# A change to a kernel

A Trainium2 kernel in raw Bass. Each change is traced through the code before it is run; then its result is given, and at the end why.

## The inputs

The reference program's inputs, by name, type and shape:

~~~text
x: float32 [128, 32, 512]
cond_128: float32 [128, 128]
fside_S_0: float32 [32]
L0_cond_W0: float32 [128, 128]
L0_cond_b0: float32 [128]
L0_cond_W1: float32 [128, 128]
L0_cond_b1: float32 [128]
L0_cond_W2: float32 [128, 8]
L0_cond_b2: float32 [8]
L0_cond_weight: float32 [8, 32, 32, 1]
L0_cond_bias_k: float32 [8, 32]
L0_attn_Wq: float32 [512, 512]
L0_attn_Wk: float32 [512, 128]
L0_attn_Wv: float32 [512, 128]
L0_attn_Wo: float32 [512, 512]
L0_cond2_weight: float32 [32, 8, 9]
L0_cond2_c_weight: float32 [32, 128]
L0_ffn_base_W: float32 [512, 512]
L0_ffn_base_b: float32 [512]
L0_ffn_router_W: float32 [15, 512]
L0_ffn_router_b: float32 [15]
L0_ffn_A: float32 [8, 16, 512]
L0_ffn_B: float32 [8, 512, 16]
L0_ffn_expert_map: int32 [15]
~~~

## The kernel

This version passes the check below. Parts that the changes do not touch are left out, as marked.

~~~python
from contextlib import ExitStack
import numpy as np
import concourse.bass as bass
from concourse import mybir
F32 = mybir.dt.float32
F32R = mybir.dt.float32r
BF16 = mybir.dt.bfloat16
I32 = mybir.dt.int32
ALU = mybir.AluOpType
ACT = mybir.ActivationFunctionType
AX = mybir.AxisListType
P = 128
B = 128
S = 32
D = 512
NB = P // S
G = B // NB
HD = 16
HALF = HD // 2
NKV = 8
NQ = 4
HK = NKV // 2
KC = D // P
PH = 4
TAPS = 9
PAD = 4
SHIFTS = 3
CG = 8
NE = 8
RANK = 16
NR = 2 * NE - 1
NAR = 144
BASE6 = 3 * P
LORA_SCALE = 2.0
NCOND = 8
VW = HD + 1
MASKED = -1e30
C_ID = 0
# ... lines 39 to 61 left out
def live(u):
    return not isinstance(u, int) or 0 <= u < G
def peeled(t, n):
    return isinstance(t, int) and t == n
def wait(eng, sem, count):
    if not isinstance(count, int) or count > 0:
        eng.wait_ge(sem, count)
def build(nc, x, cond, fside, cW0, cb0, cW1, cb1, cW2, cb2, cweight, cbias, Wq, Wk, Wv, Wo,
          convw, convc, baseW, baseb, routerW, routerb, loraA, loraB, emap, const, out):
    with ExitStack() as ctx:
# ... lines 72 to 76 left out
        ident = cst[:, C_ID:C_ID + P]
# ... lines 78 to 89 left out
        lora_hi = sb("lora_hi", [P, D], F32R)
        lora_lo = sb("lora_lo", [P, D], F32R)
        mixw = sb("mixw", [P, G, NB, S])
        mixb = sb("mixb", [P, B * S])
        convb = sb("convb", [P, B * S])
# ... lines 95 to 108 left out
        prT = raw[:, 2048:3072].rearrange("p (k n) -> p k n", k=NKV)
        raw2 = sb("raw2", [P, 4 * D])
        rawo = raw2[:, :].rearrange("p (g n) -> p g n", g=NQ)
        on = raw2[:, 0:D].rearrange("p (b n) -> p b n", b=NB)
# ... lines 113 to 115 left out
        raw3 = sb("raw3", [P, 4 * D])
        rawbase = raw3[:, :].rearrange("p (j n) -> p j n", j=PH)
        zs = raw3[:, 0:D]
        aggS = convb[:, 0:S * S].rearrange("p (i o) -> p i o", i=S)
        cwI = convb[0:NCOND, S * S:2 * S * S].rearrange("k (i o) -> k i o", i=S)
# ... lines 121 to 147 left out
        attT = sb("attT", [NCOND, P])
# ... lines 149 to 153 left out
        xm = sb("xm", [P, D])
        xr = sb("xr", [P, D])
        ys = sb("ys", [P, D])
# ... lines 157 to 166 left out
        oT_hi = sb("oT_hi", [P, NQ, NB, S], F32R)
        oT_lo = sb("oT_lo", [P, NQ, NB, S], F32R)
        x1ph = sb("x1ph", [P, NB, P + 2])
        z_hi = sb("z_hi", [P, PH, P], F32R)
        z_lo = sb("z_lo", [P, PH, P], F32R)
        arS = sb("arS", [P, NAR])
# ... lines 173 to 183 left out
        hw = sb("hw", [P, NE, RANK])
        hwT_hi = sb("hwT_hi", [P, P], F32R)
        hwT_lo = sb("hwT_lo", [P, P], F32R)
# ... lines 187 to 190 left out
        ps = ctx.enter_context(nc.psum_tensor("ps", [P, 8, 512], F32))
# ... lines 192 to 195 left out
        mixb_in2, wq_lo_pool, pads_sb, q_ps = sem("mixb_in2"), sem("wq_lo_pool"), sem("pads_sb"), sem("q_ps")
# ... lines 197 to 199 left out
        ctx_ps, ctx_sb, aggb_ps, aggb_sb = sem("ctx_ps"), sem("ctx_sb"), sem("aggb_ps"), sem("aggb_sb")
        ctx_dram, aggb_dram, mixb_in, convb_in = sem("ctx_dram"), sem("aggb_dram"), sem("mixb_in"), sem("convb_in")
        cwI_sb, cvR_sb, cv_ps, cv_sb = sem("cwI_sb"), sem("cvR_sb"), sem("cv_ps"), sem("cv_sb")
        warm_sb, aggw_ps, aggw_act, aggw_dve = sem("warm_sb"), sem("aggw_ps"), sem("aggw_act"), sem("aggw_dve")
# ... lines 204 to 207 left out
        baseT_ps, arT_ps, loraT_ps = sem("baseT_ps"), sem("arT_ps"), sem("loraT_ps")
        base_hi_sb, base_lo_sb = sem("base_hi_sb"), sem("base_lo_sb")
        ar_hi_sb, ar_lo_sb, lora_hi_sb, lora_lo_sb = sem("ar_hi_sb"), sem("ar_lo_sb"), sem("lora_hi_sb"), sem("lora_lo_sb")
        wqkv_hi_sb, wqkv_lo_sb, wo_hi_sb, wo_lo_sb = sem("wqkv_hi_sb"), sem("wqkv_lo_sb"), sem("wo_hi_sb"), sem("wo_lo_sb")
        emapF_sb, prep_sb = sem("emapF_sb"), sem("prep_sb")
        xm_in, xr_in, out_st = sem("xm_in"), sem("xr_in"), sem("out_st")
        ph_act, ph_dve = sem("ph_act"), sem("ph_dve")
        y_ps, ys_sb, y_hi_sb, y_lo_sb = sem("y_ps"), sem("ys_sb"), sem("y_hi_sb"), sem("y_lo_sb")
        qkv_ps, rope_t, qk_sb, vm_sb = sem("qkv_ps"), sem("rope_t"), sem("qk_sb"), sem("vm_sb")
        qT_ps, qT_sb, kT_sb = sem("qT_ps"), sem("qT_sb"), sem("kT_sb")
        s_ps, mx_sb, sx_sb, p_sb = sem("s_ps"), sem("mx_sb"), sem("sx_sb"), sem("p_sb")
        pT_ps, pT_sb, o_ps, rz_sb, on_sb = sem("pT_ps"), sem("pT_sb"), sem("o_ps"), sem("rz_sb"), sem("on_sb")
        oT_ps, oT_hi_sb, oT_lo_sb = sem("oT_ps"), sem("oT_hi_sb"), sem("oT_lo_sb")
        wo_ps, x1_sb, x1b_sb = sem("wo_ps"), sem("x1_sb"), sem("x1b_sb")
        z_ps, zs_sb, z_hi_sb, z_lo_sb = sem("z_ps"), sem("zs_sb"), sem("z_hi_sb"), sem("z_lo_sb")
        ar_ps, ar_sb, lg_sb, top_sb, lgs_sb = sem("ar_ps"), sem("ar_sb"), sem("lg_sb"), sem("top_sb"), sem("lgs_sb")
        ex_sb, top2_sb, rest_sb, sel_sb, selE_sb = sem("ex_sb"), sem("top2_sb"), sem("rest_sb"), sem("sel_sb"), sem("selE_sb")
        we_sb, hw_sb, hwT_ps, hwT_hi_sb, hwT_lo_sb = sem("we_sb"), sem("hw_sb"), sem("hwT_ps"), sem("hwT_hi_sb"), sem("hwT_lo_sb")
        ffn_ps, last_sb, out_sb = sem("ffn_ps"), sem("last_sb"), sem("out_sb")
# ... lines 227 to 237 left out
        def by_phase(copy, phases):
            for j in phases:
                for b in range(NB):
                    last = copy(x1ph[S * j:S * (j + 1), b, 1:P + 1], x1[S * b:S * (b + 1), j, :])
# ... lines 242 to 244 left out
        def _(sp):
# ... lines 246 to 285 left out
            sp.dma_start(mixw_dram[4 * NB:B, :, :], aggS[4 * NB:B, :, :]).then_inc(mixw_out, 16)
            sp.wait_ge(ctx_sb, 1)
# ... lines 288 to 294 left out
            sp.dma_start(convb[:, :], convb_dram.rearrange("b s -> (b s)").partition_broadcast(P)).then_inc(convb_in, 16)
            def steps(t):
                if live(t - 1):
                    wait(sp, x1_sb, t - 1)
                    sp.dma_start(xr[:, :], group(x_g, t - 1)).then_inc(xr_in, 16)
                if live(t - 3):
                    wait(sp, out_sb, t - 2)
                    sp.dma_start(group(out_g, t - 3), outS).then_inc(out_st, 16)
                if live(t + 1) and live(t + 2) and not peeled(t, -1):
                    wait(sp, y_ps, t + 2)
                    sp.dma_start(xm[:, :], group(x_g, t + 2)).then_inc(xm_in, 16)
# ... lines 306 to 313 left out
        def _(pe):
            mm = nc.tensor.matmul
            def product(dst, left, right):
                n = 0
                for c in range(len(left)):
                    (lh, ll), (rh, rl) = left[c], right[c]
                    for a, b in ((lh, rh), (lh, rl), (ll, rh)):
                        last = mm(dst, a, b, start=(n == 0), stop=(n == 3 * len(left) - 1))
# ... lines 322 to 325 left out
            nc.tensor.transpose(ps[:, 0, 0:P], condS[:, :], ident).then_inc(cT_ps, 1)
            pe.wait_ge(cT_sb, 1)
            pe.wait_ge(ld["cW0"], 16)
            mm(ps[:, 1, 0:P], cW0S[:, :], condT[:, :], start=True, stop=True).then_inc(h1_ps, 1)
            pe.wait_ge(ld["cW1"], 16)
            pe.wait_ge(h1_sb, 1)
            mm(ps[:, 1, 0:P], cW1S[:, :], h1[:, :], start=True, stop=True).then_inc(h2_ps, 1)
            pe.wait_ge(cwB_sb, 1)
            for h in range(2):
                last = mm(ps[:, 6, h * P:(h + 1) * P], cwB[:, h, :, :].rearrange("p b i -> p (b i)"), ident,
                          start=True, stop=True)
            last.then_inc(cwR_ps, 1)
            pe.wait_ge(ld["cW2"], 16)
            pe.wait_ge(h2_sb, 1)
            mm(ps[:, 1, 0:NCOND], h2r, cW2S[:, :], start=True, stop=True)
            mm(ps[:, 1, NCOND:2 * NCOND], h2[:, :], cW2S[:, :], start=True, stop=True).then_inc(lg_ps, 1)
# ... lines 342 to 344 left out
            mm(ps[:, 7, 0:S], condT[:, :], ccT[:, :], start=True, stop=True).then_inc(ctx_ps, 1)
            pe.wait_ge(att_sb, 1)
            nc.tensor.transpose(ps[0:NCOND, 0, 0:P], att, ident).then_inc(attT_ps, 1)
            pe.wait_ge(attT_sb, 1)
            pe.wait_ge(ld["cbias"], 16)
            mm(ps[:, 2, 0:S], attT[:, :], cbiasS[:, :], start=True, stop=True).then_inc(aggb_ps, 1)
            pe.wait_ge(biasR_sb, 1)
            pe.wait_ge(ones_sb, 1)
# ... lines 353 to 364 stand in the diff
                                               cst[0:S, C_ID:C_ID + S])
                last.then_inc(cv_ps, 1)
            def prepare_base(phases):
                pe.wait_ge(ld["base"], 16)
                pe.wait_ge(cv_sb, 1)
                for j in phases:
                    if j >= 2:
                        pe.wait_ge(base_lo_sb, j - 1)
                    for jo in range(PH):
                        last = nc.tensor.transpose(ps[:, 6 + j % 2, jo * P:(jo + 1) * P],
                                                   rawbase[:, jo, :].rearrange("o (p j) -> o j p", j=PH)[:, j, :],
                                                   ident)
                    last.then_inc(baseT_ps, 1)
            def prepare_ar():
# ... lines 379 to 387 stand in the diff
                                               cst[0:NR, C_ID:C_ID + NR])
                    if j % 2:
                        last.then_inc(arT_ps, 1)
            def prepare_lora():
                pe.wait_ge(ld["B"], 16 * PH)
                for j in range(PH):
                    last = nc.tensor.transpose(ps[:, 6, j * P:(j + 1) * P],
                                               rawB[:, j, :, :].rearrange("p e r -> p (e r)"), ident)
# ... lines 396 to 404 stand in the diff
            def queries(t):
                pe.wait_ge(y_hi_sb, t + 1)
                pe.wait_ge(y_lo_sb, t + 1)
                y = [(y_hi[:, c * P:(c + 1) * P], y_lo[:, c * P:(c + 1) * P]) for c in range(KC)]
                if peeled(t, 0):
                    pe.wait_ge(wqkv_hi_sb, KC)
                    pe.wait_ge(wqkv_lo_sb, 2)
                    pe.wait_ge(wq_lo_pool, 2)
# ... lines 413 to 421 stand in the diff
                    pe.wait_ge(wq_lo_pool, 3)
                product(ps[:, 1, 0:2 * P], y,
                        [(wqkv_hi[:, c, D:D + 2 * P], wqkv_lo[:, c, D:D + 2 * P]) for c in range(KC)]
                        ).then_inc(qkv_ps, 1)
            def lora(u):
                pe.wait_ge(hwT_hi_sb, u + 1)
                pe.wait_ge(hwT_lo_sb, u + 1)
                for n, (a, b) in enumerate(((hwT_hi, lora_hi), (hwT_hi, lora_lo), (hwT_lo, lora_hi))):
                    mm(ps[:, 6, 0:BASE6], a[:, :], b[:, 0:BASE6], start=False, stop=(n == 2))
                    last = mm(ps[:, 5, 0:P], a[:, :], b[:, BASE6:D], start=(n == 0), stop=(n == 2))
                last.then_inc(ffn_ps, 1)
            def project(u):
                pe.wait_ge(oT_hi_sb, u + 1)
                pe.wait_ge(oT_lo_sb, u + 1)
                o = [tuple(w[:, g, :, :].rearrange("p b q -> p (b q)") for w in (oT_hi, oT_lo)) for g in range(NQ)]
                product(ps[:, 4, :], o, [(wo_hi[:, g, :], wo_lo[:, g, :]) for g in range(NQ)]).then_inc(wo_ps, 1)
            def transpose_qk(t):
                pe.wait_ge(qk_sb, t + 1)
# ... lines 440 to 452 stand in the diff
                pe.wait_ge(vm_sb, t + 1)
                for h in range(2):
                    mm(ps[:, h, :], ident16[:, :], causal16[:, :], start=True, stop=False)
                for b in range(NB):
                    for h in range(2):
                        rows = slice(h * P // 2, (h + 1) * P // 2)
                        last = mm(ps[:, h, b * P:(b + 1) * P], qT[rows, b, :, :].rearrange("p g q -> p (g q)"),
                                  kT[rows, b, :, :].rearrange("p k m -> p (k m)"), start=False, stop=(b == NB - 1))
                        if b == NB - 1:
                            last.then_inc(s_ps, 1)
# ... lines 463 to 469 stand in the diff
                                  convW[:, s, :, :], start=(s == 0), stop=(s == SHIFTS - 1))
                last.then_inc(z_ps, 1)
            def transpose_p(t):
                pe.wait_ge(p_sb, 2 * (t + 1))
                for k in range(NKV):
                    last = nc.tensor.transpose(ps[:, 2 + k // 4, (k % 4) * P:(k % 4 + 1) * P], pr[:, k * P:(k + 1) * P], ident)
                    if k % 4 == 3:
# ... lines 477 to 483 stand in the diff
                    last = mm(ps[:, 4 + k // 4, (k % 4) * NB * VW:(k % 4 + 1) * NB * VW], prT[:, k, :],
                              vm[:, k, :, :].rearrange("p b c -> p (b c)"), start=True, stop=True)
                    if k % 4 == 3:
# ... lines 487 to 509 stand in the diff
                    pe.wait_ge(wo_hi_sb, NQ)
                    pe.wait_ge(wo_lo_sb, NQ)
                if live(t - 1):
                    project(t - 1)
# ... lines 514 to 534 stand in the diff
                    pe.wait_ge(mixw_in2, 16 * NB)
                if peeled(t, 2):
                    pe.wait_ge(mixw_in, 16 * NB)
                if live(t + 1):
# ... lines 539 to 554 stand in the diff
            act.dma_start(cW1S[:, :], cW1).then_inc(ld["cW1"], 16)
            act.dma_start(cb1S[:, :], cb1.rearrange("(p a) -> p a", a=1)).then_inc(ld["cb1"], 16)
            act.dma_start(cW2S[:, :], cW2).then_inc(ld["cW2"], 16)
# ... lines 558 to 560 left out
            def copy(dst, src):
                return nc.scalar.activation(dst, src, ACT.Copy)
# ... lines 563 to 569 left out
            nc.scalar.activation(h2r.rearrange("p (b i) -> p b i", b=NB), ps[:, 1, 0:NB].unsqueeze(2).broadcast_to([P, NB, S]),
# ... lines 571 to 576 left out
            for c in range(KC):
                act.wait_ge(ld[f"wq{c}"], 16)
                copy(wqkv_hi[:, c, 0:D].rearrange("p (g k d) -> p g k d", g=NQ, k=NKV),
                     rawq[:, c, :].rearrange("p (k g d) -> p g k d", k=NKV, g=NQ)).then_inc(wqkv_hi_sb, 1)
            def prepare_kv():
                act.wait_ge(ld["wkv"], 32)
# ... lines 583 to 589 stand in the diff
                    copy(wo_hi[:, g, :].rearrange("p (j n) -> p j n", j=PH),
                         rawo[:, g, :].rearrange("p (n j) -> p j n", j=PH)).then_inc(wo_hi_sb, 1)
            def prepare_base(phases):
                for j in phases:
                    act.wait_ge(baseT_ps, j + 1)
                    copy(base_hi[:, j, :], ps[:, 6 + j % 2, :]).then_inc(base_hi_sb, 1)
            def prepare_lora():
                act.wait_ge(loraT_ps, 1)
                copy(lora_hi[:, :], ps[:, 6, :]).then_inc(lora_hi_sb, 1)
            def prepare_ar():
                for h in range(2):
# ... lines 601 to 654 stand in the diff
            nc.gpsimd.memset(mixw[:, :, :, :], 0.0).then_inc(mixw_zero, 1)
            pool.wait_ge(ld["cw"], 16)
            nc.gpsimd.tensor_copy(cwI, cwS[:, :, :].rearrange("k o i -> k i o")).then_inc(cwI_sb, 1)
# ... lines 658 to 661 left out
            for c in (1, 3):
                pool.wait_ge(ld[f"wq{c}"], 16)
                pool.wait_ge(wqkv_hi_sb, c + 1)
                nc.gpsimd.tensor_tensor(wqkv_lo[:, c, 0:D].rearrange("p (g k d) -> p g k d", g=NQ, k=NKV),
                                        rawq[:, c, :].rearrange("p (k g d) -> p g k d", k=NKV, g=NQ),
                                        wqkv_hi[:, c, 0:D].rearrange("p (g k d) -> p g k d", g=NQ, k=NKV).bitcast(F32),
                                        ALU.subtract).then_inc(wq_lo_pool, 1)
            pool.wait_ge(ld["wkv"], 32)
            pool.wait_ge(wqkv_hi_sb, KC + 1)
            nc.gpsimd.tensor_tensor(wqkv_lo[:, :, D:D + 2 * P], rawkv, wqkv_hi[:, :, D:D + 2 * P].bitcast(F32),
                                    ALU.subtract).then_inc(wq_lo_pool, 1)
            nc.gpsimd.memset(x1ph[:, :, :], 0.0)
            nc.gpsimd.memset(ar_hi[:, :, P + NR:NAR].bitcast(F32), 0.0)
            nc.gpsimd.memset(ar_lo[:, :, P + NR:NAR].bitcast(F32), 0.0)
            nc.gpsimd.memset(convW[:, :, :, :], 0.0).then_inc(pads_sb, 1)
            def prepare_wo():
                for g in range(NQ):
                    pool.wait_ge(wo_hi_sb, g + 1)
                    nc.gpsimd.tensor_tensor(wo_lo[:, g, :].rearrange("p (j n) -> p j n", j=PH),
                                            rawo[:, g, :].rearrange("p (n j) -> p j n", j=PH),
                                            wo_hi[:, g, :].rearrange("p (j n) -> p j n", j=PH).bitcast(F32),
# ... lines 683 to 688 stand in the diff
                    nc.gpsimd.tensor_tensor(x1b, x1, basebB[:, :].rearrange("p (n j) -> p j n", j=PH),
                                            ALU.add).then_inc(x1b_sb, 1)
                if live(t + 1) and not peeled(t, -1):
                    pool.wait_ge(y_hi_sb, t + 2)
                    nc.gpsimd.tensor_tensor(y_lo[:, :], ys[:, :], y_hi[:, :].bitcast(F32),
# ... lines 694 to 705 stand in the diff
            v = nc.vector
            def minus(dst, value, hi):
                return v.tensor_tensor(dst, value, hi.bitcast(F32), ALU.subtract)
# ... lines 709 to 711 left out
            v.tensor_copy(ident16[:, :], ident)
            v.tensor_copy(causal16[:, :].rearrange("p (k m) -> p k m", m=S),
                          cst[:, C_CAUSAL:C_CAUSAL + S].unsqueeze(1).broadcast_to([P, D // S, S]))
            v.tensor_copy(vm[:, :, :, HD], seqmask.unsqueeze(1).broadcast_to([P, NKV, NB]))
            dve.wait_ge(ld["cwL"], 16)
            v.tensor_copy(cwB, cwL.unsqueeze(2).broadcast_to([P, 2, NB, S])).then_inc(cwB_sb, 1)
            dve.wait_ge(ld["convw"], 16)
            v.tensor_copy(cvR, cvS[:, :].rearrange("o (i k) -> o k i", i=CG).unsqueeze(2).broadcast_to([S, TAPS, P // CG, CG])
# ... lines 720 to 724 left out
            v.tensor_tensor(ctxb[:, :], ps[:, 7, 0:S], fsideB[:, :], ALU.add).then_inc(ctx_sb, 1)
            dve.wait_ge(lg_ps, 1)
            dve.wait_ge(ld["cb2"], 16)
            v.tensor_tensor(att2[:, :, :], ps[:, 1, 0:2 * NCOND].rearrange("p (a k) -> p a k", a=2),
                            cb2B[:, :].unsqueeze(1).broadcast_to([P, 2, NCOND]), ALU.add).then_inc(aZ, 1)
# ... lines 730 to 733 left out
            v.tensor_tensor(weighed, ps[:, 6, 0:S * NCOND].rearrange("p (k o) -> p k o", k=NCOND),
                            attE2[:, 0, :].unsqueeze(2).broadcast_to([P, NCOND, S]), ALU.mult).then_inc(weighed_sb, 1)
# ... lines 736 to 739 left out
            v.tensor_reduce(mix0, weighed.rearrange("p k o -> p o k"), AX.X, ALU.add).then_inc(mix0_sb, 1)
# ... lines 741 to 744 left out
            v.scalar_tensor_tensor(mixw[:, 0, :, :], mix0.unsqueeze(1).broadcast_to([P, NB, S]), attR2[:, 0:1],
                                   seqmask.unsqueeze(2).broadcast_to([P, NB, S]), ALU.mult, ALU.mult).then_inc(mixw0_sb, 1)
            dve.wait_ge(attT_ps, 1)
            v.tensor_copy(attT[:, :], ps[0:NCOND, 0, 0:P]).then_inc(attT_sb, 1)
            dve.wait_ge(attT_sb, 1)
            v.tensor_tensor(biasR.rearrange("k (b o) -> k b o", b=NB), attT[:, 0:NB].unsqueeze(2).broadcast_to([NCOND, NB, S]),
                            cbiasS[:, :].unsqueeze(1).broadcast_to([NCOND, NB, S]), ALU.mult).then_inc(biasR_sb, 1)
# ... lines 752 to 755 left out
            def prepare_q(c):
                dve.wait_ge(ld[f"wq{c}"], 16)
                dve.wait_ge(wqkv_hi_sb, c + 1)
                minus(wqkv_lo[:, c, 0:D].rearrange("p (g k d) -> p g k d", g=NQ, k=NKV),
                      rawq[:, c, :].rearrange("p (k g d) -> p g k d", k=NKV, g=NQ),
                      wqkv_hi[:, c, 0:D].rearrange("p (g k d) -> p g k d", g=NQ, k=NKV)).then_inc(wqkv_lo_sb, 1)
            def first_y_lo():
                dve.wait_ge(y_hi_sb, 1)
# ... lines 764 to 770 stand in the diff
                                cst[:, C_CONV:C_CONV + S].unsqueeze(1).broadcast_to([P, TAPS, S]), ALU.mult).then_inc(cv_sb, 1)
                dve.wait_ge(cv_sb, 1)
                dve.wait_ge(pads_sb, 1)
                for j in range(PH):
                    for s in range(SHIFTS):
                        at = TAPS - 1 - (PH * (s - 1) + j + PAD)
                        lo, hi = max(0, -at), min(PH, TAPS - at)
                        v.tensor_copy(convW[S * j:S * (j + 1), s, lo:hi, :], cvT[S * j:S * (j + 1), at + lo:at + hi, :])
            def prepare_base(phases):
                for j in phases:
                    dve.wait_ge(base_hi_sb, j + 1)
                    minus(base_lo[:, j, :], ps[:, 6 + j % 2, :], base_hi[:, j, :]).then_inc(base_lo_sb, 1)
            def prepare_experts():
# ... lines 784 to 786 left out
                v.tensor_tensor(selE[:, :, :], emapF[:, :].unsqueeze(1).broadcast_to([P, NE, NR]),
                                cst[:, C_E:C_E + NE].unsqueeze(2).broadcast_to([P, NE, NR]), ALU.is_equal).then_inc(emapF_sb, 1)
                dve.wait_ge(emapF_sb, 2)
# ... lines 790 to 801 stand in the diff
            def route(u):
                dve.wait_ge(ar_sb, u + 1)
                v.tensor_tensor(lg[:, :], arS[:, P:P + NR], routerbB[:, :], ALU.add).then_inc(lg_sb, 1)
# ... lines 805 to 807 left out
                v.tensor_scalar(lgs[:, :], lg[:, :], top[:, :], None, ALU.subtract).then_inc(lgs_sb, 1)
            def route2(u):
                dve.wait_ge(ex_sb, u + 1)
                v.tensor_reduce(exZ[:, :], ex[:, :], AX.X, ALU.add)
# ... lines 812 to 816 left out
                v.tensor_tensor(sel[:, :], ex[:, :], rest[:, :], ALU.subtract).then_inc(sel_sb, 1)
                dve.wait_ge(sel_sb, u + 1)
                v.tensor_tensor(selE[:, :, :], sel[:, :].unsqueeze(1).broadcast_to([P, NE, NR]), expert[:, :, :],
                                ALU.mult).then_inc(selE_sb, 1)
                dve.wait_ge(selE_sb, u + 1)
                v.tensor_reduce(we[:, :], selE[:, :, :], AX.X, ALU.add).then_inc(we_sb, 1)
                dve.wait_ge(we_sb, u + 1)
                v.scalar_tensor_tensor(hw[:, :, :], arS[:, 0:P].rearrange("p (e r) -> p e r", e=NE), exR[:, :],
                                       we[:, :].unsqueeze(2).broadcast_to([P, NE, RANK]), ALU.mult, ALU.mult
                                       ).then_inc(hw_sb, 1)
            def rope(t, n, ready, at, width):
                dve.wait_ge(ready, t + 1)
                h = width // HD
                src, a, b = (w.rearrange("p (h d) -> p h d", d=HD) for w in
                             (ps[:, n, 0:width], t1[:, at:at + width], t2[:, at:at + width]))
                v.tensor_tensor(a, src, cst[:, C_COS:C_SIN].unsqueeze(1).broadcast_to([P, h, HD]), ALU.mult)
                for to, of in ((0, HALF), (HALF, 0)):
                    last = v.tensor_tensor(b[:, :, to:to + HALF], src[:, :, of:of + HALF],
                                           cst[:, C_SIN + to:C_SIN + to + HALF].unsqueeze(1).broadcast_to([P, h, HALF]),
                                           ALU.mult)
                last.then_inc(rope_t, 1)
            def roped(t):
                dve.wait_ge(rope_t, 2 * (t + 1))
                v.tensor_tensor(qk[:, :], t1, t2[:, :], ALU.add).then_inc(qk_sb, 1)
                v.tensor_tensor(vm[:, :, :, 0:HD],
                                ps[:, 1, P:2 * P].rearrange("p (k d) -> p k d", d=HD).unsqueeze(2).broadcast_to([P, NKV, NB, HD]),
                                seqmask.unsqueeze(1).unsqueeze(3).broadcast_to([P, NKV, NB, HD]), ALU.mult).then_inc(vm_sb, 1)
            def keys(t):
                dve.wait_ge(qT_ps, t + 1)
                v.tensor_tensor(kT,
                                ps[:, 3, 0:P].rearrange("p (b m) -> p b m", m=S).unsqueeze(2).broadcast_to([P, NB, HK, S]),
                                kvmask.unsqueeze(1).unsqueeze(3).broadcast_to([P, NB, HK, S]), ALU.mult).then_inc(kT_sb, 1)
            def softmax(t):
                for h in range(2):
                    dve.wait_ge(s_ps, 2 * t + 1 + h)
                    s3 = ps[:, h, :].rearrange("p (h m) -> p h m", m=S)
                    m = mx[:, 16 * h:16 * h + 16]
                    v.tensor_reduce(m, s3, AX.X, ALU.max).then_inc(mx_sb, 1)
                    dve.wait_ge(mx_sb, 2 * t + 1 + h)
                    v.tensor_tensor(sx[:, D * h:D * h + D].rearrange("p (h m) -> p h m", m=S), s3,
                                    m.unsqueeze(2).broadcast_to([P, 16, S]), ALU.subtract).then_inc(sx_sb, 1)
            def normalize(t):
                o5 = ps[:, 4:6, 0:4 * NB * VW].rearrange("p a (k b c) -> p a k b c", k=4, b=NB)
                for a in range(2):
                    dve.wait_ge(o_ps, 2 * t + 1 + a)
                    v.reciprocal(rz[:, 4 * a:4 * a + 4, :], o5[:, a, :, :, HD]).then_inc(rz_sb, 1)
                    dve.wait_ge(rz_sb, 2 * t + 1 + a)
                    last = v.tensor_tensor(on.rearrange("p b (k d) -> p k b d", d=HD)[:, 4 * a:4 * a + 4, :, :],
                                           o5[:, a, :, :, 0:HD],
# ... lines 866 to 884 stand in the diff
                    wait(dve, out_st, 16 * (t - 3))
                    out3 = outS.rearrange("p (n j) -> p j n", j=PH)
                    v.tensor_tensor(out3[:, 0:3, :], ps[:, 6, 0:BASE6].rearrange("p (j n) -> p j n", j=3), x1b[:, 0:3, :], ALU.add)
                    v.tensor_tensor(out3[:, 3, :], ps[:, 5, 0:P], x1b[:, 3, :], ALU.add).then_inc(out_sb, 1)
                if live(t):
                    keys(t)
                if live(t - 1):
                    dve.wait_ge(wo_ps, t)
                    dve.wait_ge(xr_in, 16 * t)
# ... lines 894 to 906 stand in the diff
                if peeled(t, 0):
                    dve.wait_ge(mixb_in, 16)
                if peeled(t, 2):
# ... lines 910 to 916 stand in the diff
                    prepare_q(2)
# ... lines 918 to 946 stand in the diff
        "L0_cond2_weight", "L0_cond2_c_weight", "L0_ffn_base_W", "L0_ffn_base_b", "L0_ffn_router_W",
        "L0_ffn_router_b", "L0_ffn_A", "L0_ffn_B", "L0_ffn_expert_map"]
def kernel(**inputs):
# ... lines 950 to 962 left out
~~~

## The check

Each version is built for the chip and then run in the instruction-level simulator with its race detector on. The run must end, and the outputs must be finite and agree with the reference within bounds. A version can fail by a data race, a semaphore race, a deadlock, NaN or inf, wrong values, a read of memory that it has not written, or a refusal by the build. The simulator fills memory that was never written with NaN and refuses most reads of bytes that still belong to an earlier tile. The race detector takes semaphore waits and drains, with what follows from them, as order. Queue order serves between TensorE's matmuls and transposes, except in the row-tile case below; on another engine it does not order a compute instruction's write after an earlier compute instruction's read, whatever the distance. It also counts as data races, when nothing orders them, two engines on one PSUM bank and 32-partition quadrant, reads included; two matmuls from different row tiles of one tiling mode into one bank and quadrant; and two Pool instructions in which different Q7 cores both read or both write the same 16 partitions, the cores being counted from each operand's start partition. A wait on an engine's compute instruction covers its earlier compute instructions. Most reads of SBUF or PSUM bytes last written under another tensor's name are refused, padding included.

## Change 1, to the kernel above

~~~diff
--- before.py
+++ after.py
@@ -353,12 +353,13 @@
             mm(ps[:, 3, 0:P], ones8, biasR, start=True, stop=True).then_inc(mixb0_ps, 1)
             def mixing_weights():
                 pe.wait_ge(cwI_sb, 1)
+                pe.wait_ge(ctx_sb, 1)
                 for h in range(2):
-                    mm(ps[:, 4 + h, :], attT[:, :], cwI[:, S // 2 * h:S // 2 * (h + 1), :].rearrange("k i o -> k (i o)"),
+                    mm(ps[:, 6 + h, :], attT[:, :], cwI[:, S // 2 * h:S // 2 * (h + 1), :].rearrange("k i o -> k (i o)"),
                        start=True, stop=True).then_inc(aggw_ps, 1)
             def prepare_conv():
                 pe.wait_ge(cvR_sb, 1)
-                pe.wait_ge(ctx_sb, 1)
+                pe.wait_ge(aggw_dve, 1)
                 for k in range(TAPS):
                     last = nc.tensor.transpose(ps[:, 7, (TAPS - 1 - k) * S:(TAPS - k) * S],
                                                cvR[:, k, :, :].rearrange("o c i -> o (c i)"),
@@ -379,9 +380,8 @@
                 pe.wait_ge(ld["A"], 16)
                 pe.wait_ge(ld["R"], 16)
                 pe.wait_ge(aggw_act, 1)
-                pe.wait_ge(aggw_dve, 1)
                 for j in range(PH):
-                    at = ps[:, 4 + j // 2, :].rearrange("p (c n) -> p c n", c=2)[:, j % 2, :]
+                    at = ps[:, 4 + 2 * (j // 2), :].rearrange("p (c n) -> p c n", c=2)[:, j % 2, :]
                     nc.tensor.transpose(at[:, 0:P], rawA.rearrange("o (p j) -> o j p", j=PH)[:, j, :], ident)
                     last = nc.tensor.transpose(at[:, P:P + NR],
                                                rawR[0:NR, :].rearrange("o (p j) -> o j p", j=PH)[:, j, :],
@@ -396,9 +396,9 @@
                 last.then_inc(loraT_ps, 1)
             def mix(u):
                 pe.wait_ge(xm_in, 16 * (u + 1))
-                wait(pe, sx_sb, 2 * u - 1)
+                wait(pe, out_sb, u - 3)
                 for c in range(KC):
-                    last = mm(ps[:, 0, c * P:(c + 1) * P], xm[:, c * P:(c + 1) * P],
+                    last = mm(ps[:, 5, c * P:(c + 1) * P], xm[:, c * P:(c + 1) * P],
                               mixw[:, bass.ds(u, 1), :, :].rearrange("p a b o -> p (a b o)"),
                               start=True, stop=True)
                 last.then_inc(y_ps, 1)
@@ -413,9 +413,8 @@
                 product(ps[:, 0, :], y, [(wqkv_hi[:, c, 0:D], wqkv_lo[:, c, 0:D]) for c in range(KC)]
                         ).then_inc(q_ps, 1)
             def keys_values(t):
-                if live(t - 3):
-                    pe.wait_ge(hwT_hi_sb, t - 2)
-                    pe.wait_ge(hwT_lo_sb, t - 2)
+                if live(t - 2):
+                    pe.wait_ge(zs_sb, t - 1)
                 y = [(y_hi[:, c * P:(c + 1) * P], y_lo[:, c * P:(c + 1) * P]) for c in range(KC)]
                 if peeled(t, 0):
                     pe.wait_ge(wqkv_hi_sb, KC + 1)
@@ -440,13 +439,16 @@
                 for g in range(NQ):
                     nc.tensor.transpose(ps[:, 2, g * P:(g + 1) * P], qk[:, g * P:(g + 1) * P], ident)
                 nc.tensor.transpose(ps[:, 3, 0:P], qk[:, D:D + P], ident).then_inc(qT_ps, 1)
-            def feed_forward(u, phases):
-                for j in phases:
+            def feed_forward(u):
+                pe.wait_ge(z_hi_sb, u + 1)
+                pe.wait_ge(z_lo_sb, u + 1)
+                wait(pe, out_sb, u)
+                for j in range(PH):
                     for n, (a, b) in enumerate(((z_hi, ffn_hi), (z_hi, ffn_lo), (z_lo, ffn_hi))):
                         first, final = j == 0 and n == 0, j == PH - 1 and n == 2
                         mm(ps[:, 6, 0:BASE6], a[:, j, :], b[:, j, 0:BASE6], start=first, stop=False)
                         last = mm(ps[:, 7, 0:P + NAR], a[:, j, :], b[:, j, BASE6:D + NAR], start=first, stop=final)
-                return last
+                last.then_inc(ar_ps, 1)
             def scores(t):
                 pe.wait_ge(qT_sb, t + 1)
                 pe.wait_ge(kT_sb, t + 1)
@@ -463,7 +465,7 @@
             def conv(u):
                 pe.wait_ge(ph_act, u + 1)
                 pe.wait_ge(ph_dve, u + 1)
-                zo = ps[:, 5, :].rearrange("p (j t) -> p j t", j=PH)
+                zo = ps[:, 1, :].rearrange("p (j t) -> p j t", j=PH)
                 for b in range(NB):
                     for s in range(SHIFTS):
                         last = mm(zo[:, :, b * S:(b + 1) * S], x1ph[:, b, s:s + P],
@@ -477,7 +479,8 @@
                         last.then_inc(pT_ps, 1)
             def values(t):
                 wait(pe, x1_sb, t)
-                wait(pe, zs_sb, t)
+                if live(t + 1):
+                    pe.wait_ge(ys_sb, t + 2)
                 for k in range(NKV):
                     if k % 4 == 0:
                         pe.wait_ge(pT_sb, 2 * t + 1 + k // 4)
@@ -487,23 +490,24 @@
                         last.then_inc(o_ps, 1)
             def transpose_hw(u):
                 pe.wait_ge(hw_sb, u + 1)
-                nc.tensor.transpose(ps[:, 1, 0:P], hw[:, :, :].rearrange("p e r -> p (e r)"), ident).then_inc(hwT_ps, 1)
+                nc.tensor.transpose(ps[:, 2, 0:P], hw[:, :, :].rearrange("p e r -> p (e r)"), ident).then_inc(hwT_ps, 1)
             def transpose_o(u):
                 pe.wait_ge(on_sb, u + 1)
                 for b in range(NB):
-                    last = nc.tensor.transpose(ps[:, 4, b * P:(b + 1) * P], on[:, b, :], ident)
+                    last = nc.tensor.transpose(ps[:, 3, b * P:(b + 1) * P], on[:, b, :], ident)
                 last.then_inc(oT_ps, 1)
             def steps(t):
                 if live(t):
                     queries(t)
-                if live(t - 1):
-                    transpose_o(t - 1)
-                if live(t):
                     keys_values(t)
                 if peeled(t, 0):
                     prepare_conv()
+                    prepare_ar()
+                if peeled(t, 2):
+                    pe.wait_ge(base_lo_sb, PH)
                     prepare_lora()
-                    prepare_ar()
+                if peeled(t, 3):
+                    pe.wait_ge(lora_lo_sb, 1)
                 if live(t - 3):
                     lora(t - 3)
                 if peeled(t, 1):
@@ -514,21 +518,8 @@
                 if live(t):
                     transpose_qk(t)
                 if peeled(t, 1):
-                    pe.wait_ge(prep_sb, 2)
+                    pe.wait_ge(prep_sb, 1)
                     prepare_base((0, 1))
-                if peeled(t, 2):
-                    pe.wait_ge(base_lo_sb, PH)
-                if live(t - 2):
-                    pe.wait_ge(z_hi_sb, t - 1)
-                    pe.wait_ge(z_lo_sb, t - 1)
-                    wait(pe, out_sb, t - 2)
-                    feed_forward(t - 2, (0, 1))
-                if live(t):
-                    scores(t)
-                if peeled(t, 1):
-                    prepare_base((2, 3))
-                if live(t - 2):
-                    feed_forward(t - 2, (2, 3)).then_inc(ar_ps, 1)
                 if peeled(t, -1):
                     pe.wait_ge(mixw0_sb, 1)
                 if peeled(t, 0):
@@ -539,16 +530,26 @@
                     mix(t + 1)
                 if peeled(t, -1):
                     mixing_weights()
+                if live(t):
+                    scores(t)
+                if peeled(t, 2):
+                    pe.wait_ge(lora_lo_sb, 1)
+                if live(t - 2):
+                    feed_forward(t - 2)
+                if live(t):
+                    transpose_p(t)
+                if peeled(t, 0):
+                    pe.wait_ge(prep_sb, 1)
+                if live(t):
+                    values(t)
                 if live(t - 1):
                     conv(t - 1)
-                if live(t):
-                    transpose_p(t)
-                if peeled(t, 0):
-                    pe.wait_ge(prep_sb, 2)
-                if live(t):
-                    values(t)
+                if peeled(t, 1):
+                    prepare_base((2, 3))
                 if live(t - 2):
                     transpose_hw(t - 2)
+                if live(t):
+                    transpose_o(t)
             iterate(pe, steps)
         @block.scalar
         def _(act):
@@ -583,7 +584,7 @@
                 copy(wqkv_hi[:, :, D:D + 2 * P], rawkv).then_inc(wqkv_hi_sb, 1)
             def keep_mixing_weights():
                 act.wait_ge(aggw_ps, 1)
-                copy(aggS[:, 0:S // 2, :].rearrange("p i o -> p (i o)"), ps[:, 4, :]).then_inc(aggw_act, 1)
+                copy(aggS[:, 0:S // 2, :].rearrange("p i o -> p (i o)"), ps[:, 6, :]).then_inc(aggw_act, 1)
             def prepare_wo():
                 act.wait_ge(ld["wo"], 16 * NKV)
                 for g in range(NQ):
@@ -601,54 +602,53 @@
                     act.wait_ge(arT_ps, h + 1)
                     act.wait_ge(pads_sb, 1)
                     copy(ar_hi[:, 2 * h:2 * h + 2, 0:P + NR],
-                         ps[:, 4 + h, :].rearrange("p (c n) -> p c n", c=2)[:, :, 0:P + NR]).then_inc(ar_hi_sb, 1)
+                         ps[:, 4 + 2 * h, :].rearrange("p (c n) -> p c n", c=2)[:, :, 0:P + NR]).then_inc(ar_hi_sb, 1)
             def steps(t):
                 if live(t - 3):
                     act.wait_ge(hwT_ps, t - 2)
-                    copy(hwT_hi[:, :], ps[:, 1, 0:P]).then_inc(hwT_hi_sb, 1)
+                    copy(hwT_hi[:, :], ps[:, 2, 0:P]).then_inc(hwT_hi_sb, 1)
                 if live(t - 1):
                     act.wait_ge(oT_ps, t)
-                    copy(oT_hi[:, :, :, :], ps[:, 4, :].rearrange("p (b g q) -> p g b q", b=NB, g=NQ)).then_inc(oT_hi_sb, 1)
+                    copy(oT_hi[:, :, :, :], ps[:, 3, :].rearrange("p (b g q) -> p g b q", b=NB, g=NQ)).then_inc(oT_hi_sb, 1)
+                if live(t - 2):
+                    act.wait_ge(zs_sb, t - 1)
+                    copy(z_hi[:, :, :].rearrange("p j n -> p (j n)"), zs).then_inc(z_hi_sb, 1)
+                if peeled(t, 2):
+                    prepare_base((2, 3))
+                    prepare_lora()
                 if live(t):
                     act.wait_ge(qT_ps, t + 1)
                     copy(qT, ps[:, 2, :].rearrange("p (g b q) -> p b g q", g=NQ, b=NB)).then_inc(qT_sb, 1)
                 if peeled(t, 0):
-                    prepare_lora()
                     prepare_ar()
                 if peeled(t, 1):
                     prepare_base((0, 1))
                 if live(t - 1):
                     act.wait_ge(x1_sb, t)
                     by_phase(copy, (1, 3)).then_inc(ph_act, 1)
-                if peeled(t, 1):
-                    prepare_base((2, 3))
-                for h in range(2):
-                    if live(t):
+                if live(t):
+                    for h in range(2):
                         act.wait_ge(sx_sb, 2 * t + 1 + h)
                         nc.scalar.activation(pr.rearrange("p (h k b m) -> p h b k m", h=2, k=HK, b=NB)[:, h, :, :, :],
                                              sx.rearrange("p (h b k m) -> p h b k m", h=2, b=NB, k=HK)[:, h, :, :, :],
                                              ACT.Exp, scale=HD ** -0.5).then_inc(p_sb, 1)
-                    if h == 0 and live(t - 2):
-                        act.wait_ge(ar_ps, t - 1)
-                        copy(arS[:, :], ps[:, 7, P:P + NAR]).then_inc(ar_sb, 1)
+                    for h in range(2):
+                        act.wait_ge(pT_ps, 2 * t + 1 + h)
+                        copy(prT[:, 4 * h:4 * h + 4, :].rearrange("p k n -> p (k n)"), ps[:, 2 + h, :]).then_inc(pT_sb, 1)
+                if live(t - 2):
+                    act.wait_ge(ar_ps, t - 1)
+                    copy(arS[:, :], ps[:, 7, P:P + NAR]).then_inc(ar_sb, 1)
                 if live(t + 1):
                     act.wait_ge(ys_sb, t + 2)
                     copy(y_hi[:, :], ys[:, :]).then_inc(y_hi_sb, 1)
                 if peeled(t, -1):
                     prepare_kv()
                     keep_mixing_weights()
+                if peeled(t, 0):
+                    prepare_wo()
                 if live(t - 2):
                     act.wait_ge(lgs_sb, t - 1)
                     nc.scalar.activation(ex[:, :], lgs[:, :], ACT.Exp).then_inc(ex_sb, 1)
-                if live(t):
-                    for h in range(2):
-                        act.wait_ge(pT_ps, 2 * t + 1 + h)
-                        copy(prT[:, 4 * h:4 * h + 4, :].rearrange("p k n -> p (k n)"), ps[:, 2 + h, :]).then_inc(pT_sb, 1)
-                if live(t - 1):
-                    act.wait_ge(zs_sb, t)
-                    copy(z_hi[:, :, :].rearrange("p j n -> p (j n)"), zs).then_inc(z_hi_sb, 1)
-                if peeled(t, 0):
-                    prepare_wo()
             iterate(act, steps)
         @block.gpsimd
         def _(pool):
@@ -683,6 +683,12 @@
                                             ALU.subtract).then_inc(wo_lo_sb, 1)
             def steps(t):
                 if live(t - 2):
+                    pool.wait_ge(zs_sb, t - 1)
+                    pool.wait_ge(z_hi_sb, t - 1)
+                    nc.gpsimd.tensor_tensor(z_lo[:, :, :].rearrange("p j n -> p (j n)"), zs,
+                                            z_hi[:, :, :].rearrange("p j n -> p (j n)").bitcast(F32),
+                                            ALU.subtract).then_inc(z_lo_sb, 1)
+                if live(t - 2):
                     pool.wait_ge(x1_sb, t - 1)
                     pool.wait_ge(ld["basebB"], 16)
                     wait(pool, out_sb, t - 2)
@@ -694,12 +700,6 @@
                                             ALU.subtract).then_inc(y_lo_sb, 1)
                 if peeled(t, 0):
                     prepare_wo()
-                if live(t - 1):
-                    pool.wait_ge(zs_sb, t)
-                    pool.wait_ge(z_hi_sb, t)
-                    nc.gpsimd.tensor_tensor(z_lo[:, :, :].rearrange("p j n -> p (j n)"), zs,
-                                            z_hi[:, :, :].rearrange("p j n -> p (j n)").bitcast(F32),
-                                            ALU.subtract).then_inc(z_lo_sb, 1)
             iterate(pool, steps)
         @block.vector
         def _(dve):
@@ -764,7 +764,7 @@
                 minus(y_lo[:, :], ys[:, :], y_hi[:, :]).then_inc(y_lo_sb, 1)
             def keep_mixing_weights():
                 dve.wait_ge(aggw_ps, 2)
-                v.tensor_copy(aggS[:, S // 2:S, :].rearrange("p i o -> p (i o)"), ps[:, 5, :]).then_inc(aggw_dve, 1)
+                v.tensor_copy(aggS[:, S // 2:S, :].rearrange("p i o -> p (i o)"), ps[:, 7, :]).then_inc(aggw_dve, 1)
             def prepare_conv():
                 dve.wait_ge(cv_ps, 1)
                 v.tensor_tensor(cvT[:, :, :], ps[:, 7, 0:TAPS * S].rearrange("p (k o) -> p k o", k=TAPS),
@@ -790,12 +790,12 @@
                 v.tensor_scalar(expert[:, :, :], selE[:, :, :], LORA_SCALE, None, ALU.mult).then_inc(emapF_sb, 1)
             def prepare_lora():
                 dve.wait_ge(lora_hi_sb, 1)
-                minus(lora_lo[:, :], ps[:, 6, :], lora_hi[:, :]).then_inc(prep_sb, 1)
+                minus(lora_lo[:, :], ps[:, 6, :], lora_hi[:, :]).then_inc(lora_lo_sb, 1)
             def prepare_ar():
                 for h in range(2):
                     dve.wait_ge(ar_hi_sb, h + 1)
                     last = minus(ar_lo[:, 2 * h:2 * h + 2, 0:P + NR],
-                                 ps[:, 4 + h, :].rearrange("p (c n) -> p c n", c=2)[:, :, 0:P + NR],
+                                 ps[:, 4 + 2 * h, :].rearrange("p (c n) -> p c n", c=2)[:, :, 0:P + NR],
                                  ar_hi[:, 2 * h:2 * h + 2, 0:P + NR])
                 last.then_inc(prep_sb, 1)
                 dve.wait_ge(ld["routerbB"], 16)
@@ -866,19 +866,29 @@
                                            rz[:, 4 * a:4 * a + 4, :].unsqueeze(3).broadcast_to([P, 4, NB, HD]), ALU.mult)
                 last.then_inc(on_sb, 1)
             def steps(t):
+                if peeled(t, 2):
+                    dve.wait_ge(convb_in, 16)
+                if live(t - 2):
+                    dve.wait_ge(z_ps, t - 1)
+                    v.tensor_tensor(zs.rearrange("p (j n) -> p j n", j=PH), ps[:, 1, :].rearrange("p (j n) -> p j n", j=PH),
+                                    convb[:, bass.ds((t - 2) * P, P)].unsqueeze(1).broadcast_to([P, PH, P]),
+                                    ALU.add).then_inc(zs_sb, 1)
                 if live(t - 3):
                     dve.wait_ge(hwT_hi_sb, t - 2)
-                    minus(hwT_lo[:, :], ps[:, 1, 0:P], hwT_hi[:, :]).then_inc(hwT_lo_sb, 1)
-                if live(t):
-                    rope(t, 0, q_ps, 0, D)
+                    minus(hwT_lo[:, :], ps[:, 2, 0:P], hwT_hi[:, :]).then_inc(hwT_lo_sb, 1)
                 if live(t - 1):
                     dve.wait_ge(oT_ps, t)
                     dve.wait_ge(oT_hi_sb, t)
-                    minus(oT_lo[:, :, :, :], ps[:, 4, :].rearrange("p (b g q) -> p g b q", b=NB, g=NQ),
+                    minus(oT_lo[:, :, :, :], ps[:, 3, :].rearrange("p (b g q) -> p g b q", b=NB, g=NQ),
                           oT_hi[:, :, :, :]).then_inc(oT_lo_sb, 1)
-                if live(t):
+                if peeled(t, 2):
+                    prepare_base((2, 3))
+                if live(t):
+                    rope(t, 0, q_ps, 0, D)
                     rope(t, 1, qkv_ps, D, P)
                     roped(t)
+                if peeled(t, 2):
+                    prepare_lora()
                 if live(t - 3):
                     dve.wait_ge(ffn_ps, t - 2)
                     dve.wait_ge(last_sb, t - 2)
@@ -894,13 +904,13 @@
                     wait(dve, x1b_sb, t - 1)
                     v.tensor_tensor(x1, ps[:, 4, :].rearrange("p (j n) -> p j n", j=PH),
                                     xr[:, :].rearrange("p (n j) -> p j n", j=PH), ALU.add).then_inc(x1_sb, 1)
+                if live(t):
+                    softmax(t)
                 if peeled(t, 1):
                     prepare_base((0, 1))
                 if live(t - 1):
                     dve.wait_ge(x1_sb, t)
                     by_phase(v.tensor_copy, (0, 2)).then_inc(ph_dve, 1)
-                if live(t):
-                    softmax(t)
                 if peeled(t, -1):
                     prepare_q(0)
                     dve.wait_ge(mixb0_sb, 1)
@@ -910,7 +920,7 @@
                     dve.wait_ge(mixb_in2, 16)
                 if live(t + 1):
                     dve.wait_ge(y_ps, t + 2)
-                    v.tensor_tensor(ys[:, :].rearrange("p (c n) -> p c n", c=KC), ps[:, 0, :].rearrange("p (c n) -> p c n", c=KC),
+                    v.tensor_tensor(ys[:, :].rearrange("p (c n) -> p c n", c=KC), ps[:, 5, :].rearrange("p (c n) -> p c n", c=KC),
                                     mixb[:, bass.ds((t + 1) * P, P)].unsqueeze(1).broadcast_to([P, KC, P]),
                                     ALU.add).then_inc(ys_sb, 1)
                 if peeled(t, -1):
@@ -918,29 +928,19 @@
                     first_y_lo()
                     keep_mixing_weights()
                 if peeled(t, 0):
-                    prepare_lora()
                     prepare_ar()
                     prepare_conv()
                     prepare_experts()
-                if peeled(t, 1):
-                    prepare_base((2, 3))
                 if live(t - 2):
                     route(t - 2)
                     dve.wait_ge(x1b_sb, t - 1)
                     v.tensor_tensor(x1b[:, 3, :], ps[:, 7, 0:P], x1b[:, 3, :], ALU.add).then_inc(last_sb, 1)
-                if peeled(t, 1):
-                    dve.wait_ge(convb_in, 16)
-                if live(t - 1):
-                    dve.wait_ge(z_ps, t)
-                    v.tensor_tensor(zs.rearrange("p (j n) -> p j n", j=PH), ps[:, 5, :].rearrange("p (j n) -> p j n", j=PH),
-                                    convb[:, bass.ds((t - 1) * P, P)].unsqueeze(1).broadcast_to([P, PH, P]),
-                                    ALU.add).then_inc(zs_sb, 1)
+                if peeled(t, 0):
+                    dve.wait_ge(wo_lo_sb, 1)
+                if live(t):
+                    normalize(t)
                 if live(t - 2):
                     route2(t - 2)
-                if peeled(t, 0):
-                    dve.wait_ge(wo_lo_sb, 1)
-                if live(t):
-                    normalize(t)
             iterate(dve, steps)
 _INS = ["x", "cond_128", "fside_S_0", "L0_cond_W0", "L0_cond_b0", "L0_cond_W1", "L0_cond_b1", "L0_cond_W2",
         "L0_cond_b2", "L0_cond_weight", "L0_cond_bias_k", "L0_attn_Wq", "L0_attn_Wk", "L0_attn_Wv", "L0_attn_Wo",
~~~

### Trace

1. Hunks in order.
   - PE `mixing_weights`: banks 4/5 to 6/7, gains `ctx_sb`. `prepare_conv`: waits `aggw_dve` in place of `ctx_sb`.
   - PE `prepare_ar`: banks 4/5 to 4/6, loses `aggw_dve`.
   - `mix`: bank 0 to 5, waits `out_sb, u - 3` in place of `sx_sb`. `keys_values`: waits `zs_sb, t - 1` in place of the `hwT` pair.
   - `feed_forward`: one piece with its own waits. `conv`: bank 5 to 1. `values`: waits `ys_sb, t + 2` in place of `zs_sb`.
   - `transpose_hw`: bank 1 to 2. `transpose_o`: bank 4 to 3, now in step t.
   - PE order: `prepare_lora` moves to step 2, `conv` moves after `values`, `prepare_base((2, 3))` follows `conv` in step 1.
   - ACT: new banks; `z_hi`, base (2,3) and lora work move to step 2; `prT` and `arS` copies and `prepare_wo` reordered.
   - Pool: `z_lo` moves to the next step.
   - DVE: new banks; `zs` moves from step t (group t-1) to the start of step t (group t-2); `prepare_base((2, 3))` and `prepare_lora` move to step 2; `lora_lo_sb` replaces one `prep_sb` increment; `softmax`, `normalize` and `route2` reordered.

2. Step -1, banks 6 and 7. Could `mixing_weights` overwrite the `cwR` product in bank 6? PE waits `mixw0_sb, 1` earlier in that step, and this DVE increment follows the `weighed` read. Bank 7 had `ctxb`, read before `ctx_sb`. `prepare_conv` then writes bank 7 after `aggw_dve, 1`, and `prepare_ar` writes bank 6 after `aggw_act, 1`. All printed readers are covered.

3. Bank 5. At middle step t=10, `lora(7)` writes it, DVE's `out3[:, 3, :]` reads it and raises `out_sb` to 8; `mix(11)` waits `out_sb, 8`. DVE reads the result and raises `ys_sb` to 12; `values(10)` waits 12. At t=31 no `ys_sb` wait exists. The last reader is then output 28, and `x1_sb, 31` comes from a DVE instruction behind it, so that wait covers the read. `lora(t-3)` and `project(t-1)` follow `transpose_o(t-1)`, which waited `on_sb`.

4. Bank 1. `keys_values(10)` waits `zs_sb, 9`, the read of `conv(8)`. `conv(9)` comes after `transpose_p(10)`, whose `p_sb, 22` is downstream of both `sx_sb` increments of step 10. At t=32, `feed_forward(30)` waits `z_hi_sb, 31`, itself behind `zs_sb, 31`, before `conv(31)` writes. Bank 0 in `queries(t)` is covered by `transpose_p(t-1)`.

5. Banks 2 and 3. `transpose_o(t)` overwrites `pT` data after `values(t)` waited `pT_sb`. `transpose_qk(t+1)` waits `qk_sb`, and DVE computes `oT_lo` and `hwT_lo` before `roped`; each of those follows the ACT copy. That closes both banks.

6. Deadlock around step 2. ACT base copies need `baseT_ps` 3 and 4, issued by PE at the end of step 1; these need `base_lo_sb` 1 and 2 from DVE step 1. DVE raises `base_lo_sb` to 4 before `rope(2)`. PE waits 4, then runs `prepare_lora`; ACT copies before `qT`; DVE subtracts after `roped(2)`; PE waits `lora_lo_sb, 1` before `feed_forward(0)`. No cycle. `prep_sb` now reaches 1 through `prepare_ar`, matching the waits for 1.

7. SBUF aliases. `zs = raw3[:, 0:D]`, and `rawbase` views the same `raw3` as four blocks of 512; hence `zs` is exactly `rawbase[:, 0, :]`. Who still reads that block when group 0's `zs` is first written?
   PE step 1 is now:
   `conv(t - 1)`, group 0, raising `z_ps` to 1;
   `prepare_base((2, 3))`, whose `jo = 0` transposes read `rawbase[:, 0, :]` for j=2 and j=3;
   `transpose_o(1)`.
   Before the change, phases 2 and 3 preceded `conv(0)`, so `z_ps, 1` also covered those reads. That cover is lost.

8. Does anything else hold DVE back? Its last PE wait in step 1 is `normalize(1)` with `o_ps` 4, raised in `values(1)`, ahead of `conv(0)`. In step 2 the first waits are `convb_in, 16` and `z_ps, t - 1` = 1, followed directly by the write of `zs`. The convb load is start-up DMA work, queued by SP before its steps; it carries no order from the step 1 transposes. DVE's `prepare_base((2, 3))`, which through `base_hi_sb` 3 and 4 would give `baseT_ps` 3 and 4, stands after the `zs` write and after `oT_lo`. The `oT_ps, 2` wait, which would also cover the transposes, is likewise later.

9. In the other direction, the phase 2 and 3 transposes wait for `base_lo_sb` 1 and 2, both from DVE step 1. Neither puts them after `zs`. Thus PE's read and DVE's write of `raw3[:, 0:512]`, all 128 partitions, are unordered. The Trainium skill's overview says engines run in parallel and synchronise only through semaphores, so program position gives nothing here. A late transpose would take z values as base weights.

10. Remaining places. Pool `z_lo` waits both `zs_sb` and `z_hi_sb`. Rewriting `z_hi` follows the previous step's `ar_ps` wait on ACT. `zs` for later groups follows `ar_sb`, which implies the former `z_hi` and `z_lo` were finished. `feed_forward(u)` waits `out_sb, u` for banks 6 and 7. `x1ph` writes follow the early `z_ps` wait, through `x1_sb` for ACT. `rawB`'s storage is in left-out lines, so its later read at step 2 stays undecided.

11. Weighing: the bank moves and the wait graph hold, and no hang appears. The missing order on `raw3` exists on every run at the boundary of steps 1 and 2, before output values are compared. The forecast is a data race between DVE's first `zs` write and PE's reads of `rawbase[:, 0, :]` in phases 2 and 3; wrong values would be only its possible consequence.

Verdict before the run: it fails with a data race (chance of passing: 5 in 100).

### Result

The version failed with a data race.

~~~text
RaceCondition: Single-core race (core 0)
WRITE(raw3) without proper synchronization with prior op READ(raw3) which is PE instruction #190, but this WRITE is only synchronized with PE instructions through #189.
Prior Instruction I-436 :  PE Matmult wait:S[base_lo_sb]>=1 out=[dt.float32@ps_set+3072:[[4096, 128], [1, 128]]] in=[dt.float32@cst_set:[[240, 128], [1, 128]], dt.float32@raw3_set+2:[[2048, 128], [4, 128]]] start_tensor_calc=True stop_tensor_calc=True is_transpose=True tile_size=(128, 128) tile_position=(0, 0) 
Current Instruction I-1677 : DVE TensorTensor wait:S[z_ps]>=1 out=[dt.float32@raw3_set:[[2048, 128], [1, 512]]] in=[dt.float32@ps_set+512:[[4096, 128], [1, 512]], dt.float32@convb_set:[[4096, 128], [0, 4], [1, 128]]] op=AluOpType.add  update:S[zs_sb]++1
~~~

## Trying a fix

Steps 7 to 9 found this fault. The message's DVE write is group 0's `zs` on `raw3[:, 0:512]`; its PE read waits `base_lo_sb` >= 1, so it belongs to phase 2 of `prepare_base((2, 3))`. `z_ps` reaches PE #189, the read is #190. DVE must wait for `baseT_ps` 4 first.

~~~diff
--- before.py
+++ after.py
@@ -868,4 +868,5 @@
             def steps(t):
                 if peeled(t, 2):
+                    dve.wait_ge(baseT_ps, PH)
                     dve.wait_ge(convb_in, 16)
                 if live(t - 2):
~~~

`baseT_ps` reaches 4 on phase 3's last transpose, so the wait covers every read of `rawbase`, and later `zs` writes follow it. The transposes need `base_lo_sb` 1 and 2 from DVE step 1 and nothing from DVE step 2, so no cycle forms. The count never exceeds 4. The remaining risk is a hidden second fault, most of all the later read of `rawB`, whose storage is in left-out lines; the rest of the traced graph holds, so a pass is likely. Chance of passing: 87 in 100.

The patched version passed the check.

The pass confirms that `dve.wait_ge(baseT_ps, PH)` closes the race, and the check found no second fault, at `rawB` included; the patched version was not run on a chip. The patch cures the fault and keeps the whole change. It gives up only the overlap of group 0's `zs` write with the late transposes. Issuing `prepare_base((2, 3))` before `conv(t - 1)` on PE would be another place, not run.

## Why change 1 failed

The rule that decides the case, that a read on one engine and a later write of the same bytes on another must be ordered by semaphore waits or drains, with what follows from them, comes from the check and from the Trainium skill's architecture overview, which calls unsynchronised concurrent access to the same memory a real hazard.

The starting kernel was protected twice: PE issued phases 2 and 3 before `conv(0)`, and DVE ran `prepare_base((2, 3))` before its first `zs`.

The trace in hindsight. The forecast was right. Step 7 decided it by matching `zs` to `rawbase[:, 0, :]` and placing phases 2 and 3 after `conv(0)`; step 8 showed that no earlier DVE wait covers them, and step 9 that nothing orders the other direction. Step 10 left `rawB` open because its storage is in left-out lines; the patched version still reads it at step 2, so the check found no fault there. That pass likewise supports the bank moves and the absence of a deadlock found in steps 2 to 6.

To carry over. When one-time preparation is moved behind a loop stage that raises a semaphore, list every view of the buffers it reads, and check that the first loop write into that storage is ordered after the preparation's last read, by a wait on the preparation's own increment or on any later one that covers it. The stage's increment covers that read only if the read comes before it on the engine that raises it or is already ordered before it.
